# A change to a kernel

A Trainium2 kernel in raw Bass. Each change is traced through the code before it is run; then its result is given, and at the end why.

## The inputs

From the reference program:

~~~python
kernel_name = 'mk_gnn_ffn_d1_gnn_r8_639efb'
_drawn_inputs = setup_inputs
def setup_inputs(seed: int=0):
    np.random.seed(seed)
    _w = jnp.asarray
    def _rec_inputs():
        import jax
        import jax.numpy as jnp
        _gk = jax.random.key(seed)
        x = -0.000202 + 1 * jax.random.normal(jax.random.fold_in(_gk, 1), (6250, 256), jnp.float32)
        src = jax.random.randint(jax.random.fold_in(_gk, 2), (100000,), 0, 6250, jnp.int32)
        dst = jax.random.randint(jax.random.fold_in(_gk, 3), (100000,), 0, 6250, jnp.int32)
        _o = jnp.argsort(dst, stable=True)
        src = src[_o]
        dst = dst[_o]
        return (x, src, dst)
    x, src, dst = _rec_inputs()
    def _L0_gnn_setup():
        import jax, jax.numpy as jnp
        import numpy as np
        N_NODES = 3125
        N_EDGES = 50000
        D = 256
        key = jax.random.key(seed)
        k1, k2, k3, k4, k5 = jax.random.split(key, 5)
        feat = jax.random.normal(k1, (N_NODES, D), dtype=jnp.float32)
        src = jax.random.randint(k2, (N_EDGES,), 0, N_NODES, dtype=jnp.int32)
        dst = jax.random.randint(k3, (N_EDGES,), 0, N_NODES, dtype=jnp.int32)
        a = float(np.sqrt(6.0 / (D + D)))
        W1 = jax.random.uniform(k4, (D, D), minval=-a, maxval=a, dtype=jnp.float32)
        W2 = jax.random.uniform(k5, (D, D), minval=-a, maxval=a, dtype=jnp.float32)
        b = jnp.zeros((D,), dtype=jnp.float32)
        return {'feat': feat, 'W1': W1, 'W2': W2, 'b': b, 'src': src, 'dst': dst}
    _L0_gnn_all = _L0_gnn_setup()
    _L0_gnn_in = {k: v for k, v in _L0_gnn_all.items() if k in ('W1', 'W2', 'b')}
    del _L0_gnn_all
    def _L0_ffn_setup():
        import jax, jax.numpy as jnp
        import numpy as np
        C = 256
        HID = 1024
        E = 8
        TEMP = 1.0
        key = jax.random.key(seed)
        ks = jax.random.split(key, 7)
        x = jax.random.normal(ks[0], (8, 2048, C), dtype=jnp.float32)
        W1 = jax.random.normal(ks[1], (C, HID), dtype=jnp.float32) * 0.02
        b1 = jnp.zeros((HID,), dtype=jnp.float32)
        Wg = jax.random.normal(ks[2], (HID, E), dtype=jnp.float32) * 0.02
        bg = jnp.zeros((E,), dtype=jnp.float32)
        Wd = jax.random.normal(ks[3], (E, HID, C), dtype=jnp.float32) * 0.02
        bd = jnp.zeros((E, C), dtype=jnp.float32)
        return {'x': x, 'W1': W1, 'b1': b1, 'Wg': Wg, 'bg': bg, 'Wd': Wd, 'bd': bd}
    _L0_ffn_all = _L0_ffn_setup()
    _L0_ffn_in = {k: v for k, v in _L0_ffn_all.items() if k in ('W1', 'b1', 'Wg', 'bg', 'Wd', 'bd')}
    del _L0_ffn_all
    return {'x': x, 'src': src, 'dst': dst, 'L0_gnn_W1': _L0_gnn_in['W1'], 'L0_gnn_W2': _L0_gnn_in['W2'], 'L0_gnn_b': _L0_gnn_in['b'], 'L0_ffn_W1': _L0_ffn_in['W1'], 'L0_ffn_b1': _L0_ffn_in['b1'], 'L0_ffn_Wg': _L0_ffn_in['Wg'], 'L0_ffn_bg': _L0_ffn_in['bg'], 'L0_ffn_Wd': _L0_ffn_in['Wd'], 'L0_ffn_bd': _L0_ffn_in['bd']}
def setup_inputs(seed=0):
    import zlib
    import numpy as np
    out = dict(_drawn_inputs(seed))
    spreads = {'L0_gnn_b': (0.0, 0.8),
     'L0_ffn_b1': (0.0, 0.567),
     'L0_ffn_bg': (0.0, 0.394),
     'L0_ffn_bd': (0.0, 0.562)}
    factors = {'L0_gnn_W2': 3.847, 'L0_ffn_Wg': 2.843, 'L0_ffn_Wd': 3.247}
    for name, (base, spread) in spreads.items():
        noise = np.random.default_rng([zlib.crc32(name.encode()), seed]).standard_normal(out[name].shape)
        drawn = base * np.exp(spread * noise) if base else spread * noise
        out[name] = jnp.asarray(drawn.astype(out[name].dtype))
    for name, factor in factors.items():
        out[name] = (out[name] * factor).astype(out[name].dtype)
    return out
~~~

## The kernel

This version passes the check below. Parts that the changes do not touch are left out, as marked.

~~~python
from contextlib import ExitStack
import concourse.bass as bass
from concourse import mybir
F32 = mybir.dt.float32
BF16 = mybir.dt.bfloat16
F16 = mybir.dt.float16
I32 = mybir.dt.int32
ALU = mybir.AluOpType
ACT = mybir.ActivationFunctionType
AX = mybir.AxisListType
P = 128
N = 6250
D = 256
NE = 100000
HID = 1024
EX = 8
KD = D // P
KH = HID // P
NT = (N + P - 1) // P
LASTN = N - (NT - 1) * P
NLO = P
NHI = NT
HC = 4
ET = 4
GE = ET * P
NG = -(-NE // GE)
NET = NG * ET
WIN = 64
PER = 4
NI = NG // PER
LATE = 2
assert NI == NT and NI * PER == NG
SW = 512
NSW = -(-(N + WIN) // SW)
ACCW = NSW * SW
NB = 7
BR = NET // NB
FULLR = NE // P
RESTE = NE - FULLR * P
HR = NE // P
HT = NET // HC
NJ = (N + EX * (P - 1)) // P
UN = 4
assert NJ % UN == 0
EPS = 1e-5
FAR = 100000.0
GS = 2048.0
GC = 7
class Chain:
    def __init__(self, eng, sem):
        self.eng, self.sem, self.base, self.k = eng, sem, 0, 0
    def __call__(self, ins):
        ins.then_inc(self.sem, 1)
        self.k += 1
        self.eng.wait_ge(self.sem, self.base + self.k)
    def at(self, base):
        self.base, self.k = base, 0
    def count(self):
        return self.base + self.k
def build(nc, x, src, dst, gnn_w1, gnn_w2, gnn_b, w1, b1, wg, bg, wd, bd, out):
    ctx = ExitStack()
    with ctx:
        ctx.enter_context(nc.allow_non_contiguous_dma("small transposed bias loads"))
        def sb(name, shape, dt=F32):
            return ctx.enter_context(nc.sbuf_tensor(name, shape, dt))
        def bank(name):
            return ctx.enter_context(nc.psum_tensor(name, [P, 512], F32))
        def sem(name):
            return ctx.enter_context(nc.semaphore(name))
        g_dram = nc.dram_tensor("g_scratch", (NT * P, 2 * D), F16, kind="Internal").ap()
        tok_dram = nc.dram_tensor("tok_scratch", (NT * P, 2 * D), F32, kind="Internal").ap()
        accT = sb("accT", [P, KD, ACCW])
        big = sb("big", [P, EX * KH * D])
        wd_sb = big[:, :].rearrange("p (e c n) -> p (e c) n", e=EX, c=KH)
# ... lines 75 to 78 left out
        SO = NT * D
# ... lines 80 to 83 left out
        work = sb("work", [P, PER * ET * D + 2 * KH * P])
        rows = work[:, 0:PER * ET * D].rearrange("p (s d) -> p s d", s=PER)
        rows_h = rows.bitcast(F16)
        gtmp = work[:, 0:3 * GC * D].rearrange("p (r t d) -> p r t d", r=3, t=GC)
        hT = work[:, PER * ET * D:].rearrange("p (b c n) -> p b c n", b=2, c=KH)
        w1_sb = sb("w1_sb", [P, KD, HID])
        gw_sb = sb("gw_sb", [P, 2 * KD, D])
        gb_sb = sb("gb_sb", [P, D])
        b1_sb = sb("b1_sb", [P, KH])
        wg_sb = sb("wg_sb", [P, KH, EX])
# ... lines 94 to 100 left out
        acc1 = accT[:, 1, :]
# ... lines 102 to 109 left out
        ident = sb("ident", [P, P])
        ones = sb("ones", [P, P])
# ... lines 112 to 143 left out
        emb2 = sb("emb2", [P, D])
        sqj = sb("sqj", [P, D])
        xcat = sb("xcat", [P, 2 * D])
        xT = sb("xT", [P, 2, KD, P])
        junk = [xin[:, :], emb[:, :], emb2[:, :], sqj[:, :]]
        NJUNK = len(junk)
# ... lines 150 to 156 left out
        mv = sb("mv", [P, 2])
        rstd2 = sb("rstd2", [P, 1])
        logits = sb("logits", [P, NT, EX])
        bd_sb = acc1[:, 0:EX * D]
        LE = NT * EX
        carved = [0]
        def carve(n, dt=F32):
            at = carved[0]
            carved[0] += n
            assert carved[0] <= ACCW
            return acc0[:, at:at + n] if dt == F32 else acc0[:, at:at + n].bitcast(dt)
# ... lines 168 to 190 left out
        gring = sb("gring", [P, UN], I32)
        sring = sb("sring", [P, UN], I32)
        trow = [rows[:, s, 0:2 * D] for s in range(UN)]
        obuf = [rows[:, s, 2 * D:3 * D] for s in range(UN)]
        yb = rows[:, 0, 3 * D:4 * D]
        bkA = [bank("bkA0"), bank("bkA1")]
        bkC = bank("bkC")
        bkT = bank("bkT")
        bkE = bank("bkE")
        bkH = [bank("bkH0"), bank("bkH1")]
        bkL = bank("bkL")
        bkT2 = (bkT, bkL)
        bkY = (bkE, bkC)
# ... lines 204 to 221 left out
        xn_ready = sem("xn_ready"); xn_t = sem("xn_t"); xt_ready = sem("xt_ready")
        h_done = [sem("h_done0"), sem("h_done1")]; gelu_done = sem("gelu_done")
# ... lines 224 to 228 left out
        tok_in = [sem(f"tok_in{s}") for s in range(UN)]
        stored = [sem(f"stored{s}") for s in range(UN)]
        t2_done = sem("t2_done"); t2_read = sem("t2_read"); h2_done = sem("h2_done"); gelu2 = sem("gelu2")
        y_done = sem("y_done"); y_read = sem("y_read"); o_ready = sem("o_ready"); slots_used = sem("slots_used")
        ticks = sem("ticks")
        def wait_count(eng, s, value):
            eng.wait_ge(s, value)
            if not isinstance(value, int):
                eng.sem_inc(ticks, 1)
        block = ctx.enter_context(nc.Block())
        SEG1 = LATE + 2
        def edge_loop(eng, body):
            for i in range(SEG1):
                body(i)
            with eng.Fori(SEG1, NI) as i:
                body(i)
        @block.sync
        def _(sp):
            sp.wait_ge(pads_set, 4)
# ... lines 248 to 275 left out
            sp.dma_start(xin[:, :], x[0:P, :]).then_inc(xt_in, 16)
            sp.wait_ge(g_stored, 7 * 16)
            sp.wait_ge(acc_zero, 2)
            sp.dma_start(wd_sb, wd.rearrange("e (c p) n -> p (e c) n", p=P)).then_inc(wd_in, 16)
            def ahead(i, last):
                for s in range(PER):
                    if not last:
                        sp.wait_ge(landed[s], (i + 1) * (ET * 16))
                        sp.dma_start(idx[:, s, :], src_idx[:, bass.ds((i + 1) * (PER * ET) + s * ET, ET)])\
                          .then_inc(idx_in[s], 16)
                    if s == 2:
                        store(i)
            def store(i):
                if isinstance(i, int) and i < LATE:
                    return
                t = i - LATE
                sp.wait_ge(x2_ready, t + 1)
                sp.dma_start(xin[:, :], x[bass.ds((t + 1) * P, P), :]).then_inc(xt_in, 16)
                sp.wait_ge(xn_ready, t + 1)
                sp.dma_start(tok_dram[bass.ds(t * P, P), :], xcat[:, :]).then_inc(tok_stored, 16)
            for i in range(SEG1):
                ahead(i, False)
            with sp.Fori(SEG1, NI - 1) as i:
                ahead(i, False)
            ahead(NI - 1, True)
            t = NT - 2
            sp.wait_ge(x2_ready, t + 1)
            sp.dma_start(xin[0:LASTN, :], x[(NT - 1) * P:N, :]).then_inc(xt_in, 16)
            for t in (NT - 2, NT - 1):
                sp.wait_ge(xn_ready, t + 1)
                sp.dma_start(tok_dram[t * P:(t + 1) * P, :], xcat[:, :]).then_inc(tok_stored, 16)
            sp.dma_start(bd_sb, bd.rearrange("e n -> (e n)").partition_broadcast(P)).then_inc(bd_in, 16)
            sp.wait_ge(slots_ready, 1)
# ... lines 309 to 322 left out
        def _(pool):
# ... lines 324 to 354 left out
            def gather(s, j, done):
                pool.indirect_dma_start(rows_h[:, s, j * 2 * D:(j + 1) * 2 * D], None, g_dram[:, :],
                                        bass.IndirectOffsetOnAxis(idx[:, s, j:j + 1], 0)).then_inc(done, 16)
# ... lines 358 to 365 left out
            def body(i):
                for s in range(PER):
                    wait_count(pool, idx_in[s], (i + 1) * 16)
                    if not (isinstance(i, int) and i == 0):
                        wait_count(pool, seg_done, i * PER + s - (PER - 1))
                    for j in range(ET):
                        gather(s, j, landed[s])
            body(0)
            with pool.Fori(1, NI) as i:
                body(i)
            wait_count(pool, tok_stored, NT * 16)
            def fetch(u, s):
                wait_count(pool, gi_in[s], (u + 1) * 16)
                pool.indirect_dma_start(trow[s], None, tok_dram[:, :],
                                        bass.IndirectOffsetOnAxis(gring[:, s:s + 1], 0)).then_inc(tok_in[s], 16)
# ... lines 381 to 396 left out
        def _(act):
# ... lines 398 to 408 left out
            def reduce_row(q, t, **how):
                if q >= NJUNK:
                    act.wait_ge(act_own, q - NJUNK + 1)
                act.activation(junk[q % NJUNK], xs[:, t, :], **how).then_inc(act_own, 1)
# ... lines 413 to 433 left out
            def tile_head(t, first=False):
                act.wait_ge(xt_in, (t + 1) * 16)
                if not first:
                    act.wait_ge(fu_t, t)
                at = bass.ds(t, 1)
                act.activation(fu[:, 0, :], xin[:, :], ACT.Identity, bias=nb[:, at], scale=rstd[:, at])
                act.activation(fu[:, 1, :], xin[:, :], ACT.Identity, bias=usb[:, at], scale=usc[:, at])\
                    .then_inc(fu_ready, 1)
            def tile_gelu(t, first):
                if not first:
                    act.wait_ge(lg_done, t)
                for c in range(KH):
                    b = c // 4
                    if c % 4 == 0:
                        act.wait_ge(h_done[b], t + 1)
                    ins = act.activation(hT[:, 0, c, :], bkH[b][:, (c % 4) * P:(c % 4 + 1) * P], ACT.Gelu,
                                         bias=b1_sb[:, c:c + 1])
                ins.then_inc(gelu_done, 1)
            def tile_norms(t):
                act.wait_ge(e_ready, t + 1)
                act.activation(sqj[:, :], emb2[:, :], ACT.Square, accum_out=ss[:, :]).then_inc(ss_ready, 1)
                act.wait_ge(ss_ready, t + 1)
                act.activation(nrm[:, :], ss[:, :], ACT.Sqrt).then_inc(nrm_ready, 1)
                act.wait_ge(var_ready, t + 1)
                act.activation(sd[:, :], mv[:, 1:2], ACT.Sqrt, bias=eps_t[:, :]).then_inc(sd_ready, 1)
                act.wait_ge(xn_t, t + 1)
                act.activation(xT[:, 0, :, :], bkL[:, 0:D].rearrange("p (k n) -> p k n", k=KD), ACT.Copy)\
                    .then_inc(xt_ready, 1)
# ... lines 462 to 464 left out
            def body(i):
                if isinstance(i, int) and i < LATE:
                    return
                t = i - LATE
                if not (isinstance(t, int) and t == 0):
                    tile_gelu(t - 1, isinstance(t, int) and t == 1)
                tile_norms(t)
                tile_head(t + 1)
            edge_loop(act, body)
            for t in (NT - 2, NT - 1):
                tile_norms(t)
                if t < NT - 1:
                    tile_head(t + 1)
                tile_gelu(t - 1, False)
            tile_gelu(NT - 1, False)
            act.wait_ge(exp_in, 1)
            act.activation(ra[:, :, :], ra[:, :, :], ACT.Exp).then_inc(exp_done, 1)
            def gelu_tile(u, s, first):
                j = u * UN + s
                for b in (0, 1):
                    hb = (bkH if s % 2 == 0 else bkA)[b]
                    act.wait_ge(h2_done, 2 * j + b + 1)
                    if not first and b == 0:
                        act.wait_ge(y_done, j - 1)
                    for c in range(4):
                        ins = act.activation(hT[:, s % 2, 4 * b + c, :], hb[:, c * P:(c + 1) * P], ACT.Gelu,
                                             bias=b1_sb[:, 4 * b + c:4 * b + c + 1])
                    ins.then_inc(gelu2, 1)
            for s in range(UN):
                gelu_tile(0, s, s < 2)
            with act.Fori(1, NJ // UN) as u:
                for s in range(UN):
                    gelu_tile(u, s, False)
        @block.vector
        def _(dve):
            own = Chain(dve, dve_own)
            dve.wait_ge(consts, 13)
            dve.tensor_copy(iota_f[:, :], iota_i[:, 0:P])
            dve.tensor_copy(limf[:, :], lim_i[:, :])
            dve.tensor_copy(tid[:, :], tid_i[:, :])
            dve.tensor_copy(rank8[:, :], rank8_i[:, :])
            dve.wait_ge(hist_in, 2 * 16)
# ... lines 507 to 513 left out
            H = 4 * BR
# ... lines 515 to 526 left out
            HIST_OWN = 6
# ... lines 528 to 582 left out
            with dve.If(general != 0):
                dve.tensor_copy(slow_iota, iota_i[:, :]).then_inc(slow_added, 1)
                slow = Chain(dve, slow_own)
                SLOW_OWN = 4
# ... lines 587 to 606 left out
            def windows(n, slot2):
                dve.tensor_tensor(woh[:, slot2, :, :], iota_f[:, 0:WIN].unsqueeze(1).to_broadcast([P, ET, WIN]),
                                  rel[:, bass.ds(n * ET, ET)].unsqueeze(2).to_broadcast([P, ET, WIN]),
                                  ALU.is_equal).then_inc(oh_ready, 1)
# ... lines 611 to 619 left out
            def piece0(t, first):
                if not first:
                    dve.wait_ge(e_done, t)
                dve.tensor_copy(cnt_t[:, :], cnt_row[:, bass.ds(t * P, P)])
                dve.wait_ge(fu_t, t + 1)
                g = accT[:, :, bass.ds(t * P, P)]
                fT = bkT[:, 0:D].rearrange("p (k n) -> p k n", k=KD)
                uT = bkT[:, D:2 * D].rearrange("p (k n) -> p k n", k=KD)
                dve.tensor_tensor(lT[:, 0:KD, :], uT, g, ALU.add)
                dve.tensor_tensor(lT[:, KD:2 * KD, :], fT, g, ALU.mult).then_inc(l_ready, 1)
                dve.wait_ge(l_ready, t + 1)
            def piece1(t, first):
                dve.wait_ge(e_done, t + 1)
                loop_own(dve.tensor_scalar(reff[:, :], bkE[:, D:D + 1], 0.5, reffs[:, bass.ds(t, 1)], ALU.is_gt, ALU.mult))
                loop_own(dve.scalar_tensor_tensor(emb[:, :], bkE[:, 0:D], reff[:, :], gb_sb[:, :], ALU.mult, ALU.add))
                dve.scalar_tensor_tensor(emb2[:, :], emb[:, :], 0.01, emb[:, :], ALU.mult, ALU.max)\
                    .then_inc(e_ready, 1)
            def piece2(t, first):
                dve.wait_ge(nrm_ready, t + 1)
                loop_own(dve.tensor_scalar(rn[:, :], nrm[:, :], 1e-12, None, ALU.max))
                loop_own(dve.reciprocal(rn[:, :], rn[:, :]))
                if not first:
                    dve.wait_ge(tok_stored, t * 16)
                x2 = xcat[:, 0:D]
                dve.scalar_tensor_tensor(x2, emb2[:, :], rn[:, :], xin[:, :], ALU.mult, ALU.add).then_inc(x2_ready, 1)
                dve.wait_ge(x2_ready, t + 1)
                loop_own(dve.bn_stats(st6[:, :], x2))
                dve.sem_inc(ticks, 1)
                dve.bn_aggr(mv[:, :], st6[:, :]).then_inc(var_ready, 1)
                dve.wait_ge(sd_ready, t + 1)
                loop_own(dve.reciprocal(rstd2[:, :], sd[:, :]))
                dve.tensor_scalar(xcat[:, D:2 * D], x2, mv[:, 0:1], rstd2[:, :], ALU.subtract, ALU.mult)\
                    .then_inc(xn_ready, 1)
            def piece3(t, first):
                if not first:
                    dve.wait_ge(lg_done, t)
                    dve.tensor_tensor(logits[:, bass.ds(t - 1, 1), :], bkC[:, 0:EX].unsqueeze(1),
                                      bg_sb[:, :].unsqueeze(1), ALU.add).then_inc(lg_read, 1)
            PIECES = (piece0, piece1, piece2, piece3)
            OWN_EDGE, OWN_TILE = PER, 6
            def body(i):
                tile = not (isinstance(i, int) and i < LATE)
                loop_own.at(i * OWN_EDGE + (i - LATE) * OWN_TILE if tile else i * OWN_EDGE)
                for s in range(PER):
                    n = i * PER + s
                    if not (isinstance(i, int) and n == 0):
                        dve.wait_ge(seg_done, n)
                    windows(n + 1, (s + 1) % 2)
                    accumulate(n, s)
                    if tile:
                        PIECES[s](i - LATE, isinstance(i, int) and i == LATE)
                assert loop_own.k == OWN_EDGE + (OWN_TILE if tile else 0)
            windows(0, 0)
            edge_loop(dve, body)
            loop_own.at(NI * OWN_EDGE + (NI - LATE) * OWN_TILE)
            for t in (NT - 2, NT - 1):
                for piece in PIECES:
                    piece(t, False)
            dve.wait_ge(lg_done, NT)
            loop_own(dve.tensor_tensor(logits[:, NT - 1, :], bkC[:, 0:EX], bg_sb[:, :], ALU.add))
            r = loop_own
# ... lines 681 to 739 left out
            r(dve.tensor_copy(sidx[:, :], sidf[:, :]))
            dve.sem_inc(slots_ready, 1)
            dve.wait_ge(bd_in, 16)
            def t_copy(j, s):
                dve.wait_ge(t2_done, j + 1)
                dve.tensor_copy(xT[:, s % 2, :, :], bkT2[s % 2][:, 0:D].rearrange("p (k n) -> p k n", k=KD))\
                    .then_inc(t2_read, 1)
            def finish(u, s):
                j = u * UN + s
                e = dve.value_load(jexp_i[0:1, bass.ds(j, 1)], min_val=0, max_val=EX - 1)
                dve.wait_ge(y_done, j + 1)
                if not (isinstance(j, int) and j == 0):
                    dve.wait_ge(o_ready, j)
                dve.tensor_tensor(yb, bkY[s % 2][:, 0:D], bd_sb[:, bass.ds(e * D, D)], ALU.add).then_inc(y_read, 1)
                dve.wait_ge(y_read, j + 1)
                if not (isinstance(u, int) and u == 0):
                    dve.wait_ge(stored[s], u * 16)
                dve.scalar_tensor_tensor(obuf[s], yb, slot[:, 1, bass.ds(j, 1)], trow[s][:, 0:D], ALU.mult, ALU.add)\
                    .then_inc(o_ready, 1)
            def steps(u, first, last):
                for s in range(UN):
                    if not (last and s == UN - 1):
                        t_copy(u * UN + s + 1, (s + 1) % UN)
                    if s:
                        finish(u, s - 1)
                    elif not first:
                        finish(u - 1, UN - 1)
            t_copy(0, 0)
            steps(0, True, False)
            steps(1, False, False)
            with dve.Fori(2, NJ // UN - 1) as u:
                steps(u, False, False)
            steps(NJ // UN - 1, False, True)
            finish(NJ // UN - 1, UN - 1)
        @block.tensor
        def _(pe):
# ... lines 776 to 814 left out
            def segment(i, s):
                n = i * PER + s
                pe.wait_ge(landed[s], (i + 1) * (ET * 16))
                pe.wait_ge(oh_ready, n + 1)
                if not (isinstance(n, int) and n < 2):
                    pe.wait_ge(seg_added, n - 1)
                for h in range(KD):
                    for j in range(ET):
                        for a in (0, 1):
                            at = (2 * j + a) * D + h * P
                            mm(segp[s % 2][:, h, :], rows_h[:, s, at:at + P], woh[:, s % 2, j, :], start=j + a == 0,
                               stop=j + a == ET)
                for j in range(ET):
                    ins = mm(segc[s % 2], ones_f[:, :], woh[:, s % 2, j, :], start=j == 0, stop=j == ET - 1)
                ins.then_inc(seg_done, 1)
            def gates(t):
                pe.wait_ge(gelu_done, t + 1)
                if not (isinstance(t, int) and t == 0):
                    pe.wait_ge(lg_read, t)
                for c in range(KH):
                    ins = mm(bkC[:, 0:EX], hT[:, 0, c, :], wg_sb[:, c, :], start=c == 0, stop=c == KH - 1)
                ins.then_inc(lg_done, 1)
            def transpose_fu(t, first):
                pe.wait_ge(fu_ready, t + 1)
                if not first:
                    pe.wait_ge(l_ready, t)
                for a in range(2):
                    for k in range(KD):
                        q = a * KD + k
                        ins = tr(bkT[:, q * P:(q + 1) * P], fu[:, a, k * P:(k + 1) * P], ident[:, :])
                ins.then_inc(fu_t, 1)
            def embed(t, first):
                pe.wait_ge(l_ready, t + 1)
                if not first:
                    pe.wait_ge(e_ready, t)
                mm(bkE[:, D:D + 1], cnt_t[:, :], ones[0:1, 0:1], start=True, stop=True)
                for q in range(2 * KD):
                    ins = mm(bkE[:, 0:D], lT[:, q, :], gw_sb[:, q, :], start=q == 0, stop=q == 2 * KD - 1)
                ins.then_inc(e_done, 1)
            def transpose_xn(t, first):
                pe.wait_ge(xn_ready, t + 1)
                if not first:
                    pe.wait_ge(xt_ready, t)
                for k in range(KD):
                    ins = tr(bkL[:, k * P:(k + 1) * P], xcat[:, D + k * P:D + (k + 1) * P], ident[:, :])
                ins.then_inc(xn_t, 1)
            def hidden_bank(out_bank, xslot, b):
                for q in range(4):
                    c = 4 * b + q
                    for k in range(KD):
                        ins = mm(out_bank[:, q * P:(q + 1) * P], w1_sb[:, k, c * P:(c + 1) * P], xT[:, xslot, k, :],
                                 start=k == 0, stop=k == KD - 1)
                return ins
            def hidden(t):
                pe.wait_ge(xt_ready, t + 1)
                if not (isinstance(t, int) and t == 0):
                    pe.wait_ge(gelu_done, t)
                for b in (0, 1):
                    hidden_bank(bkH[b], 0, b).then_inc(h_done[b], 1)
            def body(i):
                tile = not (isinstance(i, int) and i < LATE)
                first = isinstance(i, int) and i == LATE
                t = i - LATE
                segment(i, 0)
                if tile:
                    transpose_fu(t, first)
                    if not first:
                        hidden(t - 1)
                segment(i, 1)
                if tile:
                    embed(t, first)
                segment(i, 2)
                if tile and not first:
                    gates(t - 1)
                segment(i, 3)
                if tile:
                    transpose_xn(t, first)
            edge_loop(pe, body)
            for t in (NT - 2, NT - 1):
                transpose_fu(t, False)
                embed(t, False)
                hidden(t - 1)
                transpose_xn(t, False)
                gates(t - 1)
            hidden(NT - 1)
            gates(NT - 1)
            pe.wait_ge(oneh_ready, 1)
# ... lines 902 to 905 left out
                pe.wait_ge(pm_oh, t + 1)
                mm(bkC[:, 0:2 * NJ], ploh[:, t % 2, :], phoh[:, t % 2, :, :].rearrange("p a j -> p (a j)"),
                   start=t == 0, stop=t == NT - 1).then_inc(pm_used, 1)
            pe.wait_ge(slots_ready, 1)
            pe.wait_ge(wd_in, 16)
            def transpose_tok(u, s, first):
                j = u * UN + s
                pe.wait_ge(tok_in[s], (u + 1) * 16)
                if not first:
                    pe.wait_ge(t2_read, j - 1)
                for k in range(KD):
                    ins = tr(bkT2[s % 2][:, k * P:(k + 1) * P], trow[s][:, D + k * P:D + (k + 1) * P], ident[:, :])
                ins.then_inc(t2_done, 1)
            def hidden2(u, s, first):
                j = u * UN + s
                pe.wait_ge(t2_read, j + 1)
                if not first:
                    pe.wait_ge(gelu2, 2 * (j - 1))
                for b in (0, 1):
                    hidden_bank((bkH, bkA)[s % 2][b], s % 2, b).then_inc(h2_done, 1)
            def expert(u, s, first):
                j = u * UN + s
                e = pe.value_load(jexp_i[0:1, bass.ds(j, 1)], min_val=0, max_val=EX - 1)
                pe.wait_ge(gelu2, 2 * (j + 1))
                if not first:
                    pe.wait_ge(y_read, j - 1)
                for c in range(KH):
                    ins = mm(bkY[s % 2][:, 0:D], hT[:, s % 2, c, :], big[:, bass.ds(e * (KH * D) + c * D, D)],
                             start=c == 0, stop=c == KH - 1)
                ins.then_inc(y_done, 1)
            def steps(u, first, last):
                for s in range(UN):
                    if s < UN - 1:
                        transpose_tok(u, s + 1, first and s + 1 < 2)
                    elif not last:
                        transpose_tok(u + 1, 0, False)
                    hidden2(u, s, first and s < 2)
                    if s:
                        expert(u, s - 1, first and s - 1 < 2)
                    elif not first:
                        expert(u - 1, UN - 1, False)
# ... lines 947 to 952 left out
def kernel(x, src, dst, L0_gnn_W1, L0_gnn_W2, L0_gnn_b, L0_ffn_W1, L0_ffn_b1, L0_ffn_Wg, L0_ffn_bg, L0_ffn_Wd,
# ... lines 954 to 961 left out
    for name, a in inputs.items():
        arrays[name] = np.ascontiguousarray(a)
        args.append(nc.dram_tensor(name, arrays[name].shape, mybir.dt.from_np(arrays[name].dtype),
                                   kind="ExternalInput").ap())
    args.append(nc.dram_tensor("out", (N, D), F32, kind="ExternalOutput").ap())
# ... lines 967 to 970 left out
~~~

## The check

Each version is built for the chip and then run in the instruction-level simulator with its race detector on. The run must end, and the outputs must be finite and agree with the reference within bounds. A version can fail by a data race, a semaphore race, a deadlock, NaN or inf, wrong values, a read of memory that it has not written, or a refusal by the build. The simulator fills memory that was never written with NaN and refuses most reads of bytes that still belong to an earlier tile.

## Change 1, to the kernel above

~~~diff
--- before.py
+++ after.py
@@ -41,6 +41,8 @@
 HT = NET // HC
 NJ = (N + EX * (P - 1)) // P
 UN = 4
+WC = 4
+WI = EX * KH // WC
 assert NJ % UN == 0
 EPS = 1e-5
 FAR = 100000.0
@@ -85,7 +87,10 @@
         rows = work[:, 0:PER * ET * D].rearrange("p (s d) -> p s d", s=PER)
         rows_h = rows.bitcast(F16)
         gtmp = work[:, 0:3 * GC * D].rearrange("p (r t d) -> p r t d", r=3, t=GC)
-        hT = work[:, PER * ET * D:].rearrange("p (b c n) -> p b c n", b=2, c=KH)
+        hT = work[:, PER * ET * D:PER * ET * D + KH * P].rearrange("p (c n) -> p c n", c=KH)
+        wtmp = work[:, PER * ET * D + KH * P:]
+        wtmp_h = wtmp.bitcast(F16).rearrange("p (c a n) -> p c a n", c=WC, a=2)
+        hs = work[:, PER * ET * D:].bitcast(F16).rearrange("p (b a n) -> p b a n", b=2, a=2)
         w1_sb = sb("w1_sb", [P, KD, HID])
         gw_sb = sb("gw_sb", [P, 2 * KD, D])
         gb_sb = sb("gb_sb", [P, D])
@@ -157,7 +162,19 @@
         mv = sb("mv", [P, 2])
         rstd2 = sb("rstd2", [P, 1])
         logits = sb("logits", [P, NT, EX])
+        wmax = sb("wmax", [P, WI])
+        wsum = sb("wsum", [P, 4])
+        bound = sb("bound", [P, 4])
+        pow2 = sb("pow2", [P, 4])
+        scale = sb("scale", [P, 4])
+        inv = sb("inv", [P, 2])
+        ident_h = sb("ident_h", [P, P], F16)
         bd_sb = acc1[:, 0:EX * D]
+        w1h = acc1[:, EX * D:EX * D + KD * HID].bitcast(F16).rearrange("p (a k n) -> p a k n", a=2, k=KD)
+        hf = acc1[:, EX * D + KD * HID:EX * D + KD * HID + 2 * KH * P].rearrange("p (b n) -> p b n", b=2)
+        bigh = big[:, :].bitcast(F16)
+        xTh = xT[:, :, :, :].rearrange("p b k n -> p b (k n)").bitcast(F16)\
+            .rearrange("p b (q n) -> p b q n", q=2 * KD)
         LE = NT * EX
         carved = [0]
         def carve(n, dt=F32):
@@ -191,6 +208,7 @@
         gring = sb("gring", [P, UN], I32)
         sring = sb("sring", [P, UN], I32)
         trow = [rows[:, s, 0:2 * D] for s in range(UN)]
+        trow_h = [rows_h[:, s, 2 * D:4 * D] for s in range(UN)]
         obuf = [rows[:, s, 2 * D:3 * D] for s in range(UN)]
         yb = rows[:, 0, 3 * D:4 * D]
         bkA = [bank("bkA0"), bank("bkA1")]
@@ -229,6 +247,9 @@
         tok_in = [sem(f"tok_in{s}") for s in range(UN)]
         stored = [sem(f"stored{s}") for s in range(UN)]
         t2_done = sem("t2_done"); t2_read = sem("t2_read"); h2_done = sem("h2_done"); gelu2 = sem("gelu2")
+        row_ready = sem("row_ready"); norm_hi = sem("norm_hi"); max_ready = sem("max_ready"); max_sum = sem("max_sum")
+        scales_set = sem("scales_set"); wd_max = sem("wd_max"); wd_split = sem("wd_split"); w1_hi = sem("w1_hi")
+        w1_split = sem("w1_split"); h_hi = sem("h_hi"); h_split = sem("h_split")
         y_done = sem("y_done"); y_read = sem("y_read"); o_ready = sem("o_ready"); slots_used = sem("slots_used")
         ticks = sem("ticks")
         def wait_count(eng, s, value):
@@ -237,11 +258,21 @@
                 eng.sem_inc(ticks, 1)
         block = ctx.enter_context(nc.Block())
         SEG1 = LATE + 2
-        def edge_loop(eng, body):
+        WD0 = SEG1 + 1
+        WD1 = WD0 + WI
+        assert WD1 + WI < NI
+        def edge_loop(eng, body, at_wd1=None):
             for i in range(SEG1):
                 body(i)
-            with eng.Fori(SEG1, NI) as i:
-                body(i)
+            if at_wd1 is None:
+                with eng.Fori(SEG1, NI) as i:
+                    body(i)
+            else:
+                with eng.Fori(SEG1, WD1) as i:
+                    body(i)
+                at_wd1()
+                with eng.Fori(WD1, NI) as i:
+                    body(i)
         @block.sync
         def _(sp):
             sp.wait_ge(pads_set, 4)
@@ -276,7 +307,7 @@
             sp.dma_start(xin[:, :], x[0:P, :]).then_inc(xt_in, 16)
             sp.wait_ge(g_stored, 7 * 16)
             sp.wait_ge(acc_zero, 2)
-            sp.dma_start(wd_sb, wd.rearrange("e (c p) n -> p (e c) n", p=P)).then_inc(wd_in, 16)
+            wd_chunks = wd.rearrange("e (c p) n -> p (e c) n", p=P)
             def ahead(i, last):
                 for s in range(PER):
                     if not last:
@@ -291,18 +322,22 @@
                 t = i - LATE
                 sp.wait_ge(x2_ready, t + 1)
                 sp.dma_start(xin[:, :], x[bass.ds((t + 1) * P, P), :]).then_inc(xt_in, 16)
-                sp.wait_ge(xn_ready, t + 1)
+                sp.wait_ge(row_ready, t + 1)
                 sp.dma_start(tok_dram[bass.ds(t * P, P), :], xcat[:, :]).then_inc(tok_stored, 16)
             for i in range(SEG1):
                 ahead(i, False)
-            with sp.Fori(SEG1, NI - 1) as i:
+            with sp.Fori(SEG1, SEG1 + WI) as i:
+                at = bass.ds((i - SEG1) * WC, WC)
+                sp.dma_start(wd_sb[:, at, :], wd_chunks[:, at, :]).then_inc(wd_in, 16)
+                ahead(i, False)
+            with sp.Fori(SEG1 + WI, NI - 1) as i:
                 ahead(i, False)
             ahead(NI - 1, True)
             t = NT - 2
             sp.wait_ge(x2_ready, t + 1)
             sp.dma_start(xin[0:LASTN, :], x[(NT - 1) * P:N, :]).then_inc(xt_in, 16)
             for t in (NT - 2, NT - 1):
-                sp.wait_ge(xn_ready, t + 1)
+                sp.wait_ge(row_ready, t + 1)
                 sp.dma_start(tok_dram[t * P:(t + 1) * P, :], xcat[:, :]).then_inc(tok_stored, 16)
             sp.dma_start(bd_sb, bd.rearrange("e n -> (e n)").partition_broadcast(P)).then_inc(bd_in, 16)
             sp.wait_ge(slots_ready, 1)
@@ -373,6 +408,16 @@
             body(0)
             with pool.Fori(1, NI) as i:
                 body(i)
+            wait_count(pool, l_ready, NT)
+            w1_flat = w1_sb[:, :, :].rearrange("p k n -> p (k n)")
+            w1_parts = w1h.rearrange("p a k n -> p a (k n)")
+            wait_count(pool, scales_set, 1)
+            w1_scaled = hf.rearrange("p b n -> p (b n)")
+            pool.tensor_scalar(w1_scaled, w1_flat, scale[:, 1:2], None, ALU.mult).then_inc(w1_hi, 1)
+            wait_count(pool, w1_hi, 1)
+            pool.tensor_copy(w1_parts[:, 0, :], w1_scaled).then_inc(w1_hi, 1)
+            wait_count(pool, w1_hi, 2)
+            pool.tensor_tensor(w1_parts[:, 1, :], w1_scaled, w1_parts[:, 0, :], ALU.subtract).then_inc(w1_split, 1)
             wait_count(pool, tok_stored, NT * 16)
             def fetch(u, s):
                 wait_count(pool, gi_in[s], (u + 1) * 16)
@@ -446,7 +491,7 @@
                     b = c // 4
                     if c % 4 == 0:
                         act.wait_ge(h_done[b], t + 1)
-                    ins = act.activation(hT[:, 0, c, :], bkH[b][:, (c % 4) * P:(c % 4 + 1) * P], ACT.Gelu,
+                    ins = act.activation(hT[:, c, :], bkH[b][:, (c % 4) * P:(c % 4 + 1) * P], ACT.Gelu,
                                          bias=b1_sb[:, c:c + 1])
                 ins.then_inc(gelu_done, 1)
             def tile_norms(t):
@@ -471,35 +516,45 @@
                 tile_norms(t)
                 tile_head(t + 1)
             edge_loop(act, body)
-            for t in (NT - 2, NT - 1):
-                tile_norms(t)
-                if t < NT - 1:
-                    tile_head(t + 1)
-                tile_gelu(t - 1, False)
+            tile_norms(NT - 2)
+            tile_head(NT - 1)
+            tile_gelu(NT - 3, False)
+            tile_norms(NT - 1)
+            tile_gelu(NT - 2, False)
             tile_gelu(NT - 1, False)
             act.wait_ge(exp_in, 1)
             act.activation(ra[:, :, :], ra[:, :, :], ACT.Exp).then_inc(exp_done, 1)
-            def gelu_tile(u, s, first):
-                j = u * UN + s
+            def t_copy(j, s):
+                act.wait_ge(t2_done, j + 1)
+                act.activation(xTh[:, s % 2, :, :], bkT2[s % 2][:, :].rearrange("p (q n) -> p q n", q=2 * KD), ACT.Copy)\
+                    .then_inc(t2_read, 1)
+            def gelu_tile(j, s, first):
                 for b in (0, 1):
                     hb = (bkH if s % 2 == 0 else bkA)[b]
                     act.wait_ge(h2_done, 2 * j + b + 1)
                     if not first and b == 0:
-                        act.wait_ge(y_done, j - 1)
-                    for c in range(4):
-                        ins = act.activation(hT[:, s % 2, 4 * b + c, :], hb[:, c * P:(c + 1) * P], ACT.Gelu,
-                                             bias=b1_sb[:, 4 * b + c:4 * b + c + 1])
+                        act.wait_ge(h_split, 2 * (j - 1))
+                    for c in range(4 * b, 4 * b + 4):
+                        ins = act.activation(hf[:, s % 2, c * P:(c + 1) * P], hb[:, (c % 4) * P:(c % 4 + 1) * P],
+                                             ACT.Gelu, bias=b1_sb[:, c:c + 1], scale=inv[:, 0:1])
                     ins.then_inc(gelu2, 1)
-            for s in range(UN):
-                gelu_tile(0, s, s < 2)
-            with act.Fori(1, NJ // UN) as u:
+            def steps(u, first, last):
                 for s in range(UN):
-                    gelu_tile(u, s, False)
+                    if not (last and s == UN - 1):
+                        t_copy(u * UN + s + 1, s + 1)
+                    gelu_tile(u * UN + s, s, first and s < 2)
+            act.wait_ge(scales_set, 1)
+            t_copy(0, 0)
+            steps(0, True, False)
+            with act.Fori(1, NJ // UN - 1) as u:
+                steps(u, False, False)
+            steps(NJ // UN - 1, False, True)
         @block.vector
         def _(dve):
             own = Chain(dve, dve_own)
             dve.wait_ge(consts, 13)
             dve.tensor_copy(iota_f[:, :], iota_i[:, 0:P])
+            dve.tensor_copy(ident_h[:, :], ident[:, :])
             dve.tensor_copy(limf[:, :], lim_i[:, :])
             dve.tensor_copy(tid[:, :], tid_i[:, :])
             dve.tensor_copy(rank8[:, :], rank8_i[:, :])
@@ -632,6 +687,8 @@
                 dve.wait_ge(e_done, t + 1)
                 loop_own(dve.tensor_scalar(reff[:, :], bkE[:, D:D + 1], 0.5, reffs[:, bass.ds(t, 1)], ALU.is_gt, ALU.mult))
                 loop_own(dve.scalar_tensor_tensor(emb[:, :], bkE[:, 0:D], reff[:, :], gb_sb[:, :], ALU.mult, ALU.add))
+                if not first:
+                    dve.wait_ge(xn_t, t)
                 dve.scalar_tensor_tensor(emb2[:, :], emb[:, :], 0.01, emb[:, :], ALU.mult, ALU.max)\
                     .then_inc(e_ready, 1)
             def piece2(t, first):
@@ -648,8 +705,13 @@
                 dve.bn_aggr(mv[:, :], st6[:, :]).then_inc(var_ready, 1)
                 dve.wait_ge(sd_ready, t + 1)
                 loop_own(dve.reciprocal(rstd2[:, :], sd[:, :]))
-                dve.tensor_scalar(xcat[:, D:2 * D], x2, mv[:, 0:1], rstd2[:, :], ALU.subtract, ALU.mult)\
-                    .then_inc(xn_ready, 1)
+                xn, parts = emb2[:, :], xcat[:, D:2 * D].bitcast(F16)
+                dve.tensor_scalar(xn, x2, mv[:, 0:1], rstd2[:, :], ALU.subtract, ALU.mult).then_inc(xn_ready, 1)
+                dve.wait_ge(xn_ready, t + 1)
+                dve.tensor_scalar(parts[:, 0:D], xn, GS, None, ALU.mult).then_inc(norm_hi, 1)
+                dve.wait_ge(norm_hi, t + 1)
+                dve.scalar_tensor_tensor(parts[:, D:2 * D], xn, GS, parts[:, 0:D], ALU.mult, ALU.subtract)\
+                    .then_inc(row_ready, 1)
             def piece3(t, first):
                 if not first:
                     dve.wait_ge(lg_done, t)
@@ -669,12 +731,61 @@
                     if tile:
                         PIECES[s](i - LATE, isinstance(i, int) and i == LATE)
                 assert loop_own.k == OWN_EDGE + (OWN_TILE if tile else 0)
+            def wd_max_piece(i):
+                dve.wait_ge(wd_in, (i - WD0 + 1) * 16)
+                dve.tensor_reduce(wmax[:, bass.ds(i - WD0, 1)], big[:, bass.ds((i - WD0) * (WC * D), WC * D)],
+                                  AX.X, ALU.max, apply_absolute_value=True).then_inc(wd_max, 1)
+            def set_scales():
+                dve.wait_ge(wd_max, WI)
+                dve.tensor_reduce(wsum[:, 0:1], wmax[:, :], AX.X, ALU.max)
+                dve.tensor_reduce(wsum[:, 1:2], w1_sb[:, :, :].rearrange("p k n -> p (k n)"), AX.X, ALU.max,
+                                  apply_absolute_value=True)
+                dve.tensor_reduce(wsum[:, 2:3], b1_sb[:, :], AX.X, ALU.max, apply_absolute_value=True)\
+                    .then_inc(max_ready, 1)
+                dve.wait_ge(max_sum, 1)
+                own(dve.tensor_scalar(bound[:, 0:3], bkT[:, 0:3], 1e-30, None, ALU.max))
+                own(dve.scalar_tensor_tensor(bound[:, 3:4], bound[:, 1:2], float(D), bound[:, 2:3], ALU.mult, ALU.add))
+                own(dve.tensor_scalar(pow2[:, :].bitcast(I32), bound[:, :].bitcast(I32), 0x7F800000, None,
+                                      ALU.bitwise_and))
+                own(dve.reciprocal(scale[:, :], pow2[:, :]))
+                own(dve.tensor_scalar(scale[:, :], scale[:, :], 2.0 ** 14, None, ALU.mult))
+                dve.tensor_scalar(inv[:, 0:1], pow2[:, 1:2], 2.0 ** -14 / GS, None, ALU.mult)
+                own(dve.tensor_scalar(inv[:, 1:2], pow2[:, 0:1], 2.0 ** -28, None, ALU.mult))
+                own(dve.tensor_scalar(inv[:, 1:2], inv[:, 1:2], pow2[:, 3:4], None, ALU.mult))
+                dve.sem_inc(scales_set, 1)
+            wd_own = Chain(dve, wd_split)
+            WD_OWN = 3
+            def wd_split_piece(i):
+                q = i - WD1
+                piece = big[:, bass.ds(q * (WC * D), WC * D)]
+                rows4 = piece.rearrange("p (c n) -> p c n", c=WC)
+                wd_own.at(q * WD_OWN)
+                wd_own(dve.tensor_scalar(wtmp_h[:, :, 0, :], rows4, scale[:, 0:1], None, ALU.mult))
+                wd_own(dve.scalar_tensor_tensor(wtmp_h[:, :, 1, :], rows4, scale[:, 0:1], wtmp_h[:, :, 0, :], ALU.mult,
+                                                ALU.subtract))
+                dve.sem_inc(ticks, 1)
+                wd_own(dve.tensor_copy(piece, wtmp))
             windows(0, 0)
-            edge_loop(dve, body)
+            for i in range(WD0):
+                body(i)
+            with dve.Fori(WD0, WD1) as i:
+                body(i)
+                wd_max_piece(i)
+            set_scales()
+            with dve.Fori(WD1, WD1 + WI) as i:
+                body(i)
+                wd_split_piece(i)
+            with dve.Fori(WD1 + WI, NI) as i:
+                body(i)
             loop_own.at(NI * OWN_EDGE + (NI - LATE) * OWN_TILE)
-            for t in (NT - 2, NT - 1):
-                for piece in PIECES:
-                    piece(t, False)
+            piece0(NT - 2, False)
+            piece1(NT - 2, False)
+            piece2(NT - 2, False)
+            piece0(NT - 1, False)
+            piece3(NT - 2, False)
+            piece1(NT - 1, False)
+            piece2(NT - 1, False)
+            piece3(NT - 1, False)
             dve.wait_ge(lg_done, NT)
             loop_own(dve.tensor_tensor(logits[:, NT - 1, :], bkC[:, 0:EX], bg_sb[:, :], ALU.add))
             r = loop_own
@@ -740,36 +851,42 @@
             r(dve.tensor_copy(sidx[:, :], sidf[:, :]))
             dve.sem_inc(slots_ready, 1)
             dve.wait_ge(bd_in, 16)
-            def t_copy(j, s):
-                dve.wait_ge(t2_done, j + 1)
-                dve.tensor_copy(xT[:, s % 2, :, :], bkT2[s % 2][:, 0:D].rearrange("p (k n) -> p k n", k=KD))\
-                    .then_inc(t2_read, 1)
+            def split(u, s, first):
+                j = u * UN + s
+                for b in (0, 1):
+                    half = slice(b * (KH * P // 2), (b + 1) * (KH * P // 2))
+                    hi, lo = hs[:, s % 2, 0, half], hs[:, s % 2, 1, half]
+                    dve.wait_ge(gelu2, 2 * j + b + 1)
+                    if not first and b == 0:
+                        dve.wait_ge(y_done, j - 1)
+                    dve.tensor_scalar(hi, hf[:, s % 2, half], scale[:, 3:4], None, ALU.mult).then_inc(h_hi, 1)
+                    dve.wait_ge(h_hi, 2 * j + b + 1)
+                    dve.scalar_tensor_tensor(lo, hf[:, s % 2, half], scale[:, 3:4], hi, ALU.mult, ALU.subtract)\
+                        .then_inc(h_split, 1)
             def finish(u, s):
                 j = u * UN + s
                 e = dve.value_load(jexp_i[0:1, bass.ds(j, 1)], min_val=0, max_val=EX - 1)
                 dve.wait_ge(y_done, j + 1)
                 if not (isinstance(j, int) and j == 0):
                     dve.wait_ge(o_ready, j)
-                dve.tensor_tensor(yb, bkY[s % 2][:, 0:D], bd_sb[:, bass.ds(e * D, D)], ALU.add).then_inc(y_read, 1)
+                dve.scalar_tensor_tensor(yb, bkY[s % 2][:, 0:D], inv[:, 1:2], bd_sb[:, bass.ds(e * D, D)], ALU.mult,
+                                         ALU.add).then_inc(y_read, 1)
                 dve.wait_ge(y_read, j + 1)
                 if not (isinstance(u, int) and u == 0):
                     dve.wait_ge(stored[s], u * 16)
                 dve.scalar_tensor_tensor(obuf[s], yb, slot[:, 1, bass.ds(j, 1)], trow[s][:, 0:D], ALU.mult, ALU.add)\
                     .then_inc(o_ready, 1)
-            def steps(u, first, last):
+            def steps(u, first):
                 for s in range(UN):
-                    if not (last and s == UN - 1):
-                        t_copy(u * UN + s + 1, (s + 1) % UN)
+                    split(u, s, first and s < 2)
                     if s:
                         finish(u, s - 1)
                     elif not first:
                         finish(u - 1, UN - 1)
-            t_copy(0, 0)
-            steps(0, True, False)
-            steps(1, False, False)
-            with dve.Fori(2, NJ // UN - 1) as u:
-                steps(u, False, False)
-            steps(NJ // UN - 1, False, True)
+            steps(0, True)
+            steps(1, False)
+            with dve.Fori(2, NJ // UN) as u:
+                steps(u, False)
             finish(NJ // UN - 1, UN - 1)
         @block.tensor
         def _(pe):
@@ -832,7 +949,7 @@
                 if not (isinstance(t, int) and t == 0):
                     pe.wait_ge(lg_read, t)
                 for c in range(KH):
-                    ins = mm(bkC[:, 0:EX], hT[:, 0, c, :], wg_sb[:, c, :], start=c == 0, stop=c == KH - 1)
+                    ins = mm(bkC[:, 0:EX], hT[:, c, :], wg_sb[:, c, :], start=c == 0, stop=c == KH - 1)
                 ins.then_inc(lg_done, 1)
             def transpose_fu(t, first):
                 pe.wait_ge(fu_ready, t + 1)
@@ -856,13 +973,13 @@
                 if not first:
                     pe.wait_ge(xt_ready, t)
                 for k in range(KD):
-                    ins = tr(bkL[:, k * P:(k + 1) * P], xcat[:, D + k * P:D + (k + 1) * P], ident[:, :])
+                    ins = tr(bkL[:, k * P:(k + 1) * P], emb2[:, k * P:(k + 1) * P], ident[:, :])
                 ins.then_inc(xn_t, 1)
-            def hidden_bank(out_bank, xslot, b):
+            def hidden_bank(out_bank, b):
                 for q in range(4):
                     c = 4 * b + q
                     for k in range(KD):
-                        ins = mm(out_bank[:, q * P:(q + 1) * P], w1_sb[:, k, c * P:(c + 1) * P], xT[:, xslot, k, :],
+                        ins = mm(out_bank[:, q * P:(q + 1) * P], w1_sb[:, k, c * P:(c + 1) * P], xT[:, 0, k, :],
                                  start=k == 0, stop=k == KD - 1)
                 return ins
             def hidden(t):
@@ -870,7 +987,7 @@
                 if not (isinstance(t, int) and t == 0):
                     pe.wait_ge(gelu_done, t)
                 for b in (0, 1):
-                    hidden_bank(bkH[b], 0, b).then_inc(h_done[b], 1)
+                    hidden_bank(bkH[b], b).then_inc(h_done[b], 1)
             def body(i):
                 tile = not (isinstance(i, int) and i < LATE)
                 first = isinstance(i, int) and i == LATE
@@ -889,13 +1006,21 @@
                 segment(i, 3)
                 if tile:
                     transpose_xn(t, first)
-            edge_loop(pe, body)
-            for t in (NT - 2, NT - 1):
-                transpose_fu(t, False)
-                embed(t, False)
-                hidden(t - 1)
-                transpose_xn(t, False)
-                gates(t - 1)
+            def sum_maxima():
+                pe.wait_ge(max_ready, 1)
+                mm(bkT[:, 0:3], ones[:, :], wsum[:, 0:3], start=True, stop=True).then_inc(max_sum, 1)
+                pe.wait_ge(scales_set, 1)
+            edge_loop(pe, body, sum_maxima)
+            transpose_fu(NT - 2, False)
+            embed(NT - 2, False)
+            hidden(NT - 3)
+            transpose_xn(NT - 2, False)
+            transpose_fu(NT - 1, False)
+            gates(NT - 3)
+            embed(NT - 1, False)
+            hidden(NT - 2)
+            transpose_xn(NT - 1, False)
+            gates(NT - 2)
             hidden(NT - 1)
             gates(NT - 1)
             pe.wait_ge(oneh_ready, 1)
@@ -906,15 +1031,18 @@
                 pe.wait_ge(pm_oh, t + 1)
                 mm(bkC[:, 0:2 * NJ], ploh[:, t % 2, :], phoh[:, t % 2, :, :].rearrange("p a j -> p (a j)"),
                    start=t == 0, stop=t == NT - 1).then_inc(pm_used, 1)
+            PRODUCTS = ((0, 0), (0, 1), (1, 0))
             pe.wait_ge(slots_ready, 1)
-            pe.wait_ge(wd_in, 16)
+            pe.wait_ge(wd_split, WI * 3)
+            pe.wait_ge(w1_split, 1)
             def transpose_tok(u, s, first):
                 j = u * UN + s
                 pe.wait_ge(tok_in[s], (u + 1) * 16)
                 if not first:
                     pe.wait_ge(t2_read, j - 1)
-                for k in range(KD):
-                    ins = tr(bkT2[s % 2][:, k * P:(k + 1) * P], trow[s][:, D + k * P:D + (k + 1) * P], ident[:, :])
+                for q in range(2 * KD):
+                    ins = mm(bkT2[s % 2][:, q * P:(q + 1) * P], trow_h[s][:, q * P:(q + 1) * P], ident_h[:, :],
+                             start=True, stop=True)
                 ins.then_inc(t2_done, 1)
             def hidden2(u, s, first):
                 j = u * UN + s
@@ -922,16 +1050,23 @@
                 if not first:
                     pe.wait_ge(gelu2, 2 * (j - 1))
                 for b in (0, 1):
-                    hidden_bank((bkH, bkA)[s % 2][b], s % 2, b).then_inc(h2_done, 1)
+                    for q in range(4):
+                        c = 4 * b + q
+                        for n, (k, wpart, xpart) in enumerate((k, wp, xp) for k in range(KD) for wp, xp in PRODUCTS):
+                            ins = mm((bkH, bkA)[s % 2][b][:, q * P:(q + 1) * P], w1h[:, wpart, k, c * P:(c + 1) * P],
+                                     xTh[:, s % 2, xpart * KD + k, :], start=n == 0, stop=n == KD * len(PRODUCTS) - 1)
+                    ins.then_inc(h2_done, 1)
             def expert(u, s, first):
                 j = u * UN + s
                 e = pe.value_load(jexp_i[0:1, bass.ds(j, 1)], min_val=0, max_val=EX - 1)
-                pe.wait_ge(gelu2, 2 * (j + 1))
+                pe.wait_ge(h_split, 2 * (j + 1))
                 if not first:
                     pe.wait_ge(y_read, j - 1)
                 for c in range(KH):
-                    ins = mm(bkY[s % 2][:, 0:D], hT[:, s % 2, c, :], big[:, bass.ds(e * (KH * D) + c * D, D)],
-                             start=c == 0, stop=c == KH - 1)
+                    for n, (hpart, wpart) in enumerate(PRODUCTS):
+                        ins = mm(bkY[s % 2][:, 0:D], hs[:, s % 2, hpart, c * P:(c + 1) * P],
+                                 bigh[:, bass.ds(e * (2 * KH * D) + (2 * c + wpart) * D, D)],
+                                 start=c + n == 0, stop=c == KH - 1 and n == len(PRODUCTS) - 1)
                 ins.then_inc(y_done, 1)
             def steps(u, first, last):
                 for s in range(UN):
~~~

### Trace

1. Hunks in diff order.
 - Constants WC=4, WI=64/4=16.
 - `hT` becomes one slot; `wtmp` and `hs` alias the same tail of `work`.
 - New small tiles, and `w1h`, `hf` in `acc1`; `bigh` and `xTh` are F16 views.
 - New semaphores; WD0=5, WD1=21; `edge_loop` can split at WD1.
 - SP: the single `wd` load becomes 16 chunk loads on `wd_in`; stores wait `row_ready`.
 - Pool: splits `w1` into F16 halves.
 - ACT: tail reordered, `t_copy` moved here, Gelu into `hf`.
 - DVE: `ident_h`, normalised rows as F16 pairs, `wd_max_piece`, `set_scales`, `wd_split_piece`, a new tail, `split`.
 - PE: `sum_maxima` in bkT, a new tail, three-product matmuls.

2. Sizes. NT=NI=49, and 37<49 satisfies the assert. `wtmp` has 1024 fp32 = 2048 halves = 4·2·256. `hs` has 2048 fp32 = 4096 halves = 2·2·1024. `hf` ends at 2048+2048+2048=6144 words of ACCW=6656. NJ=7266//128=56, 14 trips of 4. New tiles are a few hundred bytes per partition. The shapes agree.

3. F16 views. Row fp32 columns D:2D are halves 2D:4D, which is `trow_h`. The piece copy puts chunk c as hi then lo, D halves each; `e * (2 * KH * D) + (2 * c + wpart) * D` reads that. Does the fp32 `tensor_copy(piece, wtmp)` of packed bits make NaN? The upper half is a finite fp16, at most 0x7BFF, so its fp32 exponent is never all ones. Closed.

4. Scales. `bound` is a sum of partition maxima, at least the true maximum, so scaled weights stay below 2^15. |xn|≤16, times 2048 is at most 32768, below fp16 overflow. Output factors: `inv[0]`=pow2[1]·2^-14/GS undoes GS and w1; `inv[1]`=pow2[0]·pow2[3]·2^-28 undoes both second-layer scales. For h near 1 the bound is near 2000, giving scale about 8; hi and lo still hold about 20 bits. No wrong values arise here.

5. `emb2` now holds xn. Writer: `dve.tensor_scalar(xn, ...)`. The earlier reader on ACT (Square) precedes `nrm_ready`, which DVE has awaited. PE reads it in `transpose_xn`; the next write in `piece1` has `dve.wait_ge(xn_t, t)`. The row DMA waits `row_ready`, and the next `xcat` write waits `tok_stored`. Ordered.

6. `set_scales` at WD1. DVE finishes body(20), signals `max_ready`; PE, after body(20), writes bkT[:,0:3]. The last bkT reader, piece0(18), ended before its `l_ready` wait on DVE. DVE reads bkT after `max_sum`; PE goes on only after `scales_set`, so transpose_fu(19) cannot overwrite it. `w1_sb` and `b1_sb` reach DVE through earlier gates: `lg_done` follows PE and ACT uses. The value of `own` at this point depends on lines left out, so no finding is drawn.

7. Tail. PE: fu(47), embed(47), hidden(46), xn(47), fu(48), gates(46), embed(48), hidden(47), xn(48), gates(47), hidden(48), gates(48). ACT: norms(47), head(48), gelu(46), norms(48), gelu(47), gelu(48). fu(48) needs fu_ready 49 from head(48), which follows norms(47), which needs xn_t 48 from xn(47), already earlier on PE. gates(46) needs gelu_done 47. DVE p3(47) needs lg_done 47 from gates(46), after p0(48) whose fu_t 49 comes before gates(46). gates(48) needs lg_read 48 from p3(48), which needs lg_done 48. No cycle.

8. Expert loop. PE issues transpose(j+1), hidden2(j), expert(j-1); ACT t_copy(j+1), gelu(j); DVE split(j), finish(j-1). For j=2: gelu waits h_split 2 (split 0), split waits y_done 1 (expert 0), expert 1 waits h_split 4. Each producer stands earlier in its queue. For the last tile, j=55, ACT skips `t_copy` and DVE ends with `finish(13, 3)`. `hs` slot 0 overlays `hT`, last read by gates(48) before `lg_done` 49, which DVE awaits. `hf` is Pool's scratch first; `w1_split` orders Pool, PE and then ACT. Pool's overwrite of `acc1` waits `l_ready` 49, the end of the last aggregate read. Other uses of `acc1` in lines left out are not guessed at.

9. The chunk loads of `wd`. SP, trips 4..19: `sp.dma_start(wd_sb[:, at, :], wd_chunks[:, at, :]).then_inc(wd_in, 16)`, then `ahead(i, False)`. DVE, trips 5..20: `dve.wait_ge(wd_in, (i - WD0 + 1) * 16)` at the end of the body. Question: is chunk k+1 held back until chunk k has landed?
 First trips: SP trip 4 issues chunk 0, then its `ahead(4)` waits `landed` and `row_ready` for t=2, which DVE body(4) gives. SP trip 5 then issues chunk 1. DVE waits for `wd_in`≥16 only at the end of body(5). No wait by SP, direct or through DVE, names chunk 0's completion before chunk 1 starts.
 Middle: SP trip 10 issues chunk 6 after row_ready of body(9); DVE has at that point passed only the end of body(8), which waited 64, chunks 0..3. Chunks 5 and 6 can be in flight while DVE waits for 80.
 Last: DVE trip 20 waits 256, the total of all sixteen; that one is sound.

10. Does issue order save it? All sixteen go out on SP's queue. The Trainium skill's page "DMA: Bandwidth & Descriptors" states that completion is not FIFO per issuing engine, and that when two DMAs in flight share one semaphore a wait for the earlier total can be met by early completions of the later DMA. So issue order alone does not rule out that the value 16 at DVE trip 5 is a mix of chunk 0 and chunk 1 increments.

11. Comparison with the printed shared semaphores. `xt_in`: the next x load is behind `x2_ready`, after ACT and DVE consumed the previous one. `tok_stored`: the next store is behind `row_ready`, which is behind DVE's wait for the previous store. `idx_in[s]`, `tok_in[s]` and `stored[s]` are one per slot; `landed[s]` is awaited at whole four-gather totals. The chunk loads on `wd_in` have no such guard: none waits for DVE to consume the previous chunk.

12. Forecast. Steps 2 to 8 close. The `wd_in` waits of step 9 look as if they could be met by increments of different DMAs in flight; later reads of the same chunk in `wd_split_piece` are safe because `wd_max` and the total of 256 came first. What is least certain is whether the detector orders same-queue DMA completions. The likeliest first failure is a semaphore race on `wd_in`, found at the first intermediate wait.

Verdict before the run: it fails with a semaphore race (chance of passing: 33 in 100).

### Result

The version passed the check.

## Why change 1 passed

A near version was refused by the build:

~~~text
ValueError: I-617: Engine Pool is invalid for TensorScalarPtr instruction. Must be DVE. A scalar_tensor_tensor runs only on the Vector engine (DVE), and the compiler refuses the program. Use nc.vector.scalar_tensor_tensor
  line 1099, in kernel: build(nc, *args)
  line 357, in build: @block.gpsimd
  line 417, in _: pool.scalar_tensor_tensor(w1_parts[:, 1, :], w1_flat, scale[:, 1:2], w1_parts[:, 0, :], ALU.mult,
~~~

From that version to this one:

~~~diff
--- before.py
+++ after.py
@@ -413,8 +413,10 @@
             w1_parts = w1h.rearrange("p a k n -> p a (k n)")
             wait_count(pool, scales_set, 1)
-            pool.tensor_scalar(w1_parts[:, 0, :], w1_flat, scale[:, 1:2], None, ALU.mult).then_inc(w1_hi, 1)
+            w1_scaled = hf.rearrange("p b n -> p (b n)")
+            pool.tensor_scalar(w1_scaled, w1_flat, scale[:, 1:2], None, ALU.mult).then_inc(w1_hi, 1)
             wait_count(pool, w1_hi, 1)
-            pool.scalar_tensor_tensor(w1_parts[:, 1, :], w1_flat, scale[:, 1:2], w1_parts[:, 0, :], ALU.mult,
-                                      ALU.subtract).then_inc(w1_split, 1)
+            pool.tensor_copy(w1_parts[:, 0, :], w1_scaled).then_inc(w1_hi, 1)
+            wait_count(pool, w1_hi, 2)
+            pool.tensor_tensor(w1_parts[:, 1, :], w1_scaled, w1_parts[:, 0, :], ALU.subtract).then_inc(w1_split, 1)
             wait_count(pool, tok_stored, NT * 16)
             def fetch(u, s):
@@ -762,4 +764,5 @@
                 wd_own(dve.scalar_tensor_tensor(wtmp_h[:, :, 1, :], rows4, scale[:, 0:1], wtmp_h[:, :, 0, :], ALU.mult,
                                                 ALU.subtract))
+                dve.sem_inc(ticks, 1)
                 wd_own(dve.tensor_copy(piece, wtmp))
             windows(0, 0)
~~~

The place most exposed to refusal is Pool's split of `w1` into F16 halves. The near version formed the low half with `pool.scalar_tensor_tensor(w1_parts[:, 1, :], w1_flat, scale[:, 1:2], w1_parts[:, 0, :], ALU.mult, ...)`. The message decides that case: scalar_tensor_tensor runs only on the Vector engine, so the program is refused.

This version has three Pool instructions, and its build shows they are accepted. `tensor_scalar` writes the scaled fp32 weights to `w1_scaled`, `tensor_copy` rounds them to the high half, and `tensor_tensor(..., ALU.subtract)` forms the low half. The waits for `w1_hi` 1 and 2 put each write before its reader.

The scratch is `hf`, 2·KH·P = 2048 words, exactly KD·HID. Its next writer is ACT's Gelu. That waits `h2_done`, which PE raises only after `pe.wait_ge(w1_split, 1)`, so the scratch is finished with by then.

The added `dve.sem_inc(ticks, 1)` is not tied to the message; no run printed isolates its effect.

The shared `wd_in` did not fail the check either. Whether its early waits are safe on a chip was not run.

The trace in hindsight. Step 12 and the verdict went wrong as a forecast. The counting in step 9 is right: at DVE's wait for 80, chunks 5 and 6 can be in flight. The DMA page describes a hazard when in-flight DMAs share one semaphore. But step 12 turned this into a simulator failure while conceding that the detector's treatment of same-queue completions was uncertain. No printed line shows it reporting such a pair, and the passing run did not.

The place not visited is Pool's three new instructions. Step 1 only says "Pool: splits `w1` into F16 halves", and step 8 checks the order around `hf`, never whether each operation is legal on Pool. Reading `pool.tensor_scalar`, `pool.tensor_copy` and `pool.tensor_tensor` one by one would have shown that no fused two-operation form with a tensor second operand is used there, unlike DVE's splits. The remaining counts recheck.

To carry over. When a change moves a high/low split to Pool, check each instruction's legality on that engine, since the build refuses scalar_tensor_tensor there, and follow the scratch to its next writer. Before forecasting a race on a shared DMA semaphore, trace which of its DMAs the waiting engine already knows complete, also through later DMAs on the same queue and engines.
